# A change to a kernel

A Trainium2 kernel in raw Bass. Each change is traced through the code before it is run; then its result is given, and at the end why.

## The inputs

From the reference program:

~~~python
kernel_name = 'mk_decoder_postln_d1_seqx_r8_a3f4e9'
~~~

The reference program's inputs, by name, type and shape:

~~~text
x: float32 [4, 256, 256]
ctx_2048: float32 [4, 256, 256]
L0_attn_Wq1: float32 [256, 128]
L0_attn_Wq2: float32 [128, 512]
L0_attn_Wk1: float32 [256, 128]
L0_attn_Wk2: float32 [128, 512]
L0_attn_Wv: float32 [256, 512]
L0_attn_Wo: float32 [512, 256]
L0_attn_norm_w: float32 [512]
L0_ffn_w_gate: float32 [1024, 256]
L0_ffn_w_up: float32 [1024, 256]
L0_ffn_w_down: float32 [256, 1024]
~~~

## The kernel

This version passes the check below. Parts that the changes do not touch are left out, as marked.

~~~python
from contextlib import ExitStack
import concourse.bass as bass
from concourse import mybir
F32 = mybir.dt.float32
F32R = mybir.dt.float32r
ALU = mybir.AluOpType
ACT = mybir.ActivationFunctionType
AX_X = mybir.AxisListType.X
P = 128
B = 4
T = 256
TT = T // P
E = 256
EC = E // P
HD = 128
C = 512
CC = C // P
H = 8
D = T // H
Q = P // D
HP = H // 2
F = 1024
FC = F // P
FP = FC // 2
RMS_EPS = 1e-6
LN_EPS = 1e-5
STACK = 3 * D
# ... lines 28 to 51 stand in the diff
        def sb(name, shape, dt=F32):
            return stack.enter_context(nc.sbuf_tensor(name, shape, dt))
        def sem(name):
            return stack.enter_context(nc.semaphore(name))
        def halves(name, shape):
            return sb(name + "_hi", shape, F32R), sb(name + "_lo", shape, F32R)
        w_low = halves("w_low", [P, 2, EC, HD])
        w_high = halves("w_high", [P, 2, C])
        w_v = halves("w_v", [P, EC, C])
        w_o = halves("w_o", [P, CC, E])
        w_gate = halves("w_gate", [P, EC, F])
        w_up = halves("w_up", [P, EC, F])
        w_down = halves("w_down", [P, FC, E])
        prob = sb("prob", [P, H, EC, E])
        raw = prob[:, :, :, :].rearrange("p (s h) c e -> p s (h c e)", s=4)
        normw = sb("normw", [P, CC])
        res_i = sb("res_i", [P, 2, TT, E])
        res = sb("res", [P, B, TT, E])
        xt_raw = sb("xt_raw", [P, 2, EC, T])
        xt = halves("xt", [P, 2, EC, T])
        low = halves("low", [P, 2, T])
        tan = sb("tan", [P, CC, T])
        dec = sb("dec", [P, CC, T])
# ... lines 75 to 79 left out
        x1_h = halves("x1_h", [P, TT, E])
        ctx_t = sb("ctx_t", [P, B, EC, T])
# ... lines 82 to 98 left out
        rms = sb("rms", [P, TT])
# ... lines 100 to 105 left out
        in_xt = [sem("in_xt0"), sem("in_xt1")]
        in_x = [sem("in_x0"), sem("in_x1")]
        in_ctx, in_ctxt = sem("in_ctx"), sem("in_ctxt")
        in_low, in_high, in_v, in_o, in_norm = (sem(n) for n in ("in_low", "in_high", "in_v", "in_o", "in_norm"))
        in_ffn = [sem(f"in_ffn{c}") for c in range(6)]
        low_w_hi, low_w_lo = sem("low_w_hi"), sem("low_w_lo")
        high_w_hi, high_w_lo = sem("high_w_hi"), sem("high_w_lo")
        v_w_hi, v_w_lo = sem("v_w_hi"), sem("v_w_lo")
        o_scaled, o_w_hi, o_w_lo = sem("o_scaled"), sem("o_w_hi"), sem("o_w_lo")
        ffn_w_hi, ffn_w_lo = sem("ffn_w_hi"), sem("ffn_w_lo")
        xt_hi, xt_lo = sem("xt_hi"), sem("xt_lo")
        consts, const_v = sem("consts"), sem("const_v")
        low_done, low_hi, low_lo = sem("low_done"), sem("low_hi"), sem("low_lo")
        value_done, decay_done, query_done = sem("value_done"), sem("decay_done"), sem("query_done")
        tan1, tan2, dec_done, kv_done = sem("tan1"), sem("tan2"), sem("dec_done"), sem("kv_done")
        state_done, qtan, silu_done, out_done = sem("state_done"), sem("qtan"), sem("silu_done"), sem("out_done")
        sq_done, o_hi, o_lo = sem("sq_done"), sem("o_hi"), sem("o_lo")
        squares_done, sq_turned, ms_done, rms_done = sem("squares_done"), sem("sq_turned"), sem("ms_done"), sem("rms_done")
        mixed_done = sem("mixed_done")
        added = [sem(f"added{n}") for n in range(3)]
        bn_done = [sem(f"bn_done{n}") for n in range(3)]
        mv_done = [sem(f"mv_done{n}") for n in range(3)]
        ve_done = [sem(f"ve_done{n}") for n in range(3)]
        rstd_done = [sem(f"rstd_done{n}") for n in range(3)]
        normed = [sem(f"normed{n}") for n in range(3)]
        ctx_hi, ctx_lo, ctx_stacked = sem("ctx_hi"), sem("ctx_lo"), sem("ctx_stacked")
        x1_hi, x1_lo, x_stacked, x_moved = sem("x1_hi"), sem("x1_lo"), sem("x_stacked"), [sem("x_moved0"), sem("x_moved1")]
        x_out = sem("x_out")
        scores_done, top_done, top_turned = sem("scores_done"), sem("top_done"), sem("top_turned")
        neg_hi, neg_lo, neg_stacked = sem("neg_hi"), sem("neg_lo"), sem("neg_stacked")
        shifted_done, exp_done, sums_done, context_done = sem("shifted_done"), sem("exp_done"), sem("sums_done"), sem("context_done")
        sum_turned, inv_done, inv_spread, weighed = sem("sum_turned"), sem("inv_done"), sem("inv_spread"), sem("weighed")
        x_turned, x2_hi, x2_lo = sem("x_turned"), sem("x2_hi"), sem("x2_lo")
        hidden_done, gtan, gate_done, g_done = sem("hidden_done"), sem("gtan"), sem("gate_done"), sem("g_done")
        g_hi, g_lo, down_done = sem("g_hi"), sem("g_lo"), sem("down_done")
        stored = sem("stored")
        freed_by = {"value": kv_done, "decay": tan1, "query": silu_done, "scores": top_done,
# ... lines 143 to 154 stand in the diff
                    held[n % len(ring)] = step
                    n += 1
# ... lines 157 to 163 stand in the diff
        def _(sp):
            out_v = out.rearrange("b (t p) e -> b p t e", p=P)
            def load_xt(b):
                if b >= 2:
                    sp.wait_ge(xt_lo, b - 1)
                sp.dma_start(xt_raw[:, b % 2, :, :].rearrange("p c t -> p (c t)"), xT[b]).then_inc(in_xt[b % 2], 16)
            def load_x(b):
                if b >= 2:
                    sp.wait_ge(x_out, 16 * (b - 1))
                    sp.wait_ge(x1_lo, b - 1)
                sp.dma_start(res_i[:, b % 2, :, :].rearrange("p t e -> p (t e)"), x[b]).then_inc(in_x[b % 2], 16)
            def load_ctx(b):
                if b >= 1:
                    sp.wait_ge(ctx_lo, b)
                sp.dma_start(ctx_raw[:, :, :].rearrange("p t e -> p (t e)"), ctx[b]).then_inc(in_ctx, 16)
            def stack_rows(dst, parts, b, done):
                for n, src in enumerate(parts):
                    to = dst[n * D:(n + 1) * D, :, :].rearrange("p (j t) e -> p j (t e)", j=Q)
                    sp.dma_start(to.bitcast(F32), src[:, :, :].rearrange("p t e -> p (t e)").bitcast(F32)).then_inc(done, 16)
            def stack_ctx(b):
                sp.wait_ge(ctx_hi, b + 1)
                sp.wait_ge(ctx_lo, b + 1)
                if b >= 1:
                    sp.wait_ge(shifted_done, HP * b)
                stack_rows(c_stack, (ctx_h[0], ctx_h[1], ctx_h[0]), b, ctx_stacked)
            def stack_x(b):
                sp.wait_ge(x1_hi, b + 1)
                sp.wait_ge(x1_lo, b + 1)
                if b >= 1:
                    sp.wait_ge(shifted_done, HP * b)
                stack_rows(x_stack, (x1_h[0], x1_h[0], x1_h[1]), b, x_stacked)
            def move_x(b):
                sp.wait_ge(normed[0], b + 1)
                sp.dma_start(x1_dram[b], res_i[:, b % 2, :, :].rearrange("p t e -> p (t e)")).then_inc(x_out, 16)
                sp.wait_ge(x_out, 16 * (b + 1))
                sp.dma_start(res[:, b, :, :].rearrange("p t e -> p (t e)"),
                             x1_dram[b].rearrange("(d j) e -> j d e", j=Q)).then_inc(x_moved[b % 2], 16)
            def stack_max(b):
                for n, ready in ((0, neg_hi), (1, neg_lo)):
                    sp.wait_ge(ready, b + 1)
                    if b >= 1 and n == 0:
                        sp.wait_ge(shifted_done, HP * b)
                    row = x_stack[STACK + n:STACK + n + 1, :, :].rearrange("p h (c m) -> p (h c) m", c=EC)
                    sp.dma_start(row.bitcast(F32), neg[n][:, :].bitcast(F32)).then_inc(neg_stacked, 16)
            def load_ffn(c):
                slot = c % 4
                if c < 4:
                    sp.wait_ge([low_w_lo, high_w_lo, v_w_lo, o_w_lo][c], 1)
                else:
                    sp.wait_ge(ffn_w_lo, c - 3)
                sp.dma_start(raw[:, slot, :], w_ffn[:, c, :]).then_inc(in_ffn[c], 16)
# ... lines 215 to 256 stand in the diff
            def product(dst, weights, moving, terms, last=None):
                n = 0
                for term in terms:
                    for wn, xn in ((0, 0), (0, 1), (1, 0)):
                        ins = nc.tensor.matmul(dst, weights[wn](term), moving[xn](term),
                                               start=(n == 0), stop=(n == 3 * len(terms) - 1))
                        n += 1
                return ins
            def low_proj(b, i):
                ps = place["low", b, i]
                pe.wait_ge(low_w_hi, 1)
                pe.wait_ge(low_w_lo, 1)
                pe.wait_ge(xt_hi, b + 1)
                pe.wait_ge(xt_lo, b + 1)
                for w in range(2):
                    ins = product(ps[:, w * T:(w + 1) * T], [lambda c, h=h: w_low[h][:, w, c, :] for h in (0, 1)],
                                  [lambda c, h=h: xt[h][:, b % 2, c, :] for h in (0, 1)], range(EC))
                ins.then_inc(low_done, 1)
            def value_proj(b, i):
                ps = place["value", b, i]
                pe.wait_ge(v_w_hi, 1)
                pe.wait_ge(v_w_lo, 1)
                for cc in range(CC):
                    ins = product(ps[:, cc, :], [lambda c, h=h: w_v[h][:, c, cc * P:(cc + 1) * P] for h in (0, 1)],
                                  [lambda c, h=h: xt[h][:, b % 2, c, :] for h in (0, 1)], range(EC))
                ins.then_inc(value_done, 1)
            def high_proj(kind, b, i):
                ps = place[kind, b, i]
# ... lines 285 to 289 left out
                for cc in range(CC):
                    ins = product(ps[:, cc, :], [lambda c, h=h: w_high[h][:, w, cc * P:(cc + 1) * P] for h in (0, 1)],
                                  [lambda c, h=h: low[h][:, w, :] for h in (0, 1)], range(1))
                ins.then_inc(done, 1)
            def squares(b, i):
                ps = place["squares", b, i]
# ... lines 296 to 298 left out
                for cc in range(CC):
                    for j in range(Q):
                        ins = nc.tensor.matmul(ps[j * D:(j + 1) * D, 0:TT * D], ones[:, :], sq[:, cc, :, j, :],
                                               start=(cc == 0), stop=(cc == CC - 1))
                ins.then_inc(squares_done, 1)
            def mixed(b, i):
                ps = place["mixed", b, i]
# ... lines 306 to 327 left out
            def shifted(b, i):
                ps = place["shifted", b, i]
                pe.wait_ge(neg_stacked, 32 * (b + 1))
                for h in range(2):
                    for c in range(EC):
                        ins = nc.tensor.matmul(ps[:, 2 * h + c, :], c_stack[0:ROWS, 2 * i + h, c * P:(c + 1) * P],
                                               x_stack[0:ROWS, 2 * i + h, :], start=True, stop=True)
                ins.then_inc(shifted_done, 1)
            def sums(b, i):
                ps = place["sums", b, i]
                pe.wait_ge(exp_done, HP * (b + 1))
                for n in range(TT * EC):
                    t, c = n // EC, n % EC
                    for j in range(Q):
                        ins = nc.tensor.matmul(ps[j * D:(j + 1) * D, 0:E], pick[:, t, :], prob[:, TT * j + t, c, :],
                                               start=(n == 0), stop=(n == TT * EC - 1))
                ins.then_inc(sums_done, 1)
            def context(b, i):
                ps = place["context", b, i]
                if b == 0:
                    pe.wait_ge(in_ctxt, 16)
                for t in range(TT):
                    for c in range(EC):
                        for j in range(Q):
                            first = t * P + j * D
                            ins = nc.tensor.matmul(ps[j * D:(j + 1) * D, t * E:(t + 1) * E],
# ... lines 354 to 356 left out
            def turn_x(b, i):
                ps = place["turn_x", b, i]
                pe.wait_ge(normed[1], b + 1)
                for c in range(EC):
                    for t in range(TT):
                        ins = nc.tensor.transpose(ps[:, c * T + t * P:c * T + (t + 1) * P],
                                                  res[:, b, t, c * P:(c + 1) * P], ident[:, :])
                ins.then_inc(x_turned, 1)
            def hidden(b, i):
                ps = place["hidden", b, i]
# ... lines 367 to 370 left out
                for n, w in enumerate((w_gate, w_up)):
                    for k in range(2):
                        first = (2 * i + k) * P
                        ins = product(ps[:, 2 * n + k, :], [lambda c, h=h: w[h][:, c, first:first + P] for h in (0, 1)],
                                      [lambda c, h=h: x2t[h][:, c, :] for h in (0, 1)], range(EC))
                ins.then_inc(hidden_done, 1)
            def down(b, i):
                ps = place["down", b, i]
                if b == 0:
# ... lines 380 to 402 stand in the diff
                if b >= 1:
                    act.wait_ge(query_done, b)
                nc.scalar.activation(low[0][:, :, :], ps[:, :].rearrange("p (w t) -> p w t", w=2), ACT.Copy).then_inc(low_hi, 1)
            def decay(b, i):
                ps = place["decay", b, 0]
                act.wait_ge(decay_done, b + 1)
                if b >= 1:
                    act.wait_ge(squares_done, b)
                if b == 0:
                    act.wait_ge(const_v, 1)
# ... lines 413 to 418 stand in the diff
                if b >= 1:
                    act.wait_ge(out_done, b)
                nc.scalar.activation(gat[:, :, :], ps[:, :, :], ACT.Tanh, scale=0.5).then_inc(qtan, 1)
            def outputs(b, i):
                act.wait_ge(out_done, b + 1)
                act.wait_ge(kv_done, b + 1)
                act.wait_ge(dec_done, b + 1)
                nc.scalar.activation(tan[:, :, :], dec[:, :, :], ACT.Square).then_inc(sq_done, 1)
                if b >= 1:
                    act.wait_ge(mixed_done, b)
                nc.scalar.activation(o[0][:, :, :], dec[:, :, :], ACT.Copy).then_inc(o_hi, 1)
            def negate(b, i):
# ... lines 431 to 433 left out
                nc.scalar.activation(neg[0][:, :], place["turn_max", b, 0][0:2 * H, 0:P], ACT.Copy, scale=-1.0).then_inc(neg_hi, 1)
            def exp(b, i):
                act.wait_ge(shifted_done, HP * b + i + 1)
# ... lines 437 to 441 left out
                nc.scalar.activation(prob[:, 2 * i:2 * i + 2, :, :].rearrange("p h c e -> p (h c) e"),
                                     place["shifted", b, i][:, :, :], ACT.Exp, scale=ATT_SCALE).then_inc(exp_done, 1)
            def x2_high(b, i):
                act.wait_ge(x_turned, b + 1)
                if b >= 1:
                    act.wait_ge(hidden_done, FP * b)
                nc.scalar.activation(x2t[0][:, :, :], place["turn_x", b, 0][:, :].rearrange("p (c t) -> p c t", c=EC),
                                     ACT.Copy).then_inc(x2_hi, 1)
            def gate(b, i):
                n = FP * b + i
                act.wait_ge(hidden_done, n + 1)
                if n >= 2:
                    act.wait_ge(g_lo, n - 1)
                    act.wait_ge(g_hi, n - 1)
                nc.scalar.activation(gu[:, n % 2, :].rearrange("p (k t) -> p k t", k=2),
                                     place["hidden", b, i][:, 0:2, :], ACT.Tanh, scale=0.5).then_inc(gtan, 1)
            def g_high(b, i):
# ... lines 459 to 473 stand in the diff
            nc.vector.memset(quarter[:, :], 0.25)
            nc.vector.memset(ones[:, :], 1.0).then_inc(const_v, 1)
            def split_xt(b, i):
                s = b % 2
# ... lines 478 to 493 stand in the diff
                                            w_high[0][:, :, :], ALU.subtract).then_inc(high_w_lo, 1)
# ... lines 495 to 500 stand in the diff
                nc.vector.tensor_tensor(low[1][:, :, :], ps[:, :].rearrange("p (w t) -> p w t", w=2), low[0][:, :, :],
                                        ALU.subtract).then_inc(low_lo, 1)
# ... lines 503 to 514 stand in the diff
                dve.wait_ge(dec_done, b + 1)
                dve.wait_ge(kv_done, b + 1)
                for cc in range(CC):
                    nc.vector.tensor_tensor_scan(hid[:, cc, :], dec[:, cc, :], hid[:, cc, :], 0.0, ALU.mult,
                                                 ALU.subtract).then_inc(state_done, 1)
            def silu(b, i):
                dve.wait_ge(qtan, b + 1)
                nc.vector.scalar_tensor_tensor(out=gat[:, :, :], in0=gat[:, :, :], scalar=1.0, in1=place["query", b, 0][:, :, :],
                                               op0=ALU.add, op1=ALU.mult).then_inc(silu_done, 1)
                dve.wait_ge(silu_done, b + 1)
                dve.wait_ge(state_done, CC * (b + 1))
                for cc in range(CC):
                    ins = nc.vector.tensor_tensor(dec[:, cc, :].rearrange("p (t d j) -> p t j d", t=TT, j=Q),
                                                  gat[:, cc, :].rearrange("p (t j d) -> p t j d", t=TT, j=Q),
                                                  hid[:, cc, :].rearrange("p (t j d) -> p t j d", t=TT, j=Q), ALU.mult)
                ins.then_inc(out_done, 1)
            def turn_squares(b, i):
# ... lines 532 to 535 left out
            def norm_stats(n, b, tile):
                if b >= 1:
                    dve.wait_ge(mv_done[n], TT * b)
                for t in range(TT):
                    nc.vector.bn_stats(bn[:, n, t, :], tile[:, t, :]).then_inc(bn_done[n], 1)
                if b >= 1:
                    dve.wait_ge(normed[n], b)
                for t in range(TT):
                    dve.wait_ge(bn_done[n], TT * b + t + 1)
                    nc.vector.bn_aggr(mv[:, n, t, :], bn[:, n, t, :]).then_inc(mv_done[n], 1)
            def norm_apply(n, b, tile):
                dve.wait_ge(rstd_done[n], b + 1)
                for t in range(TT):
                    ins = nc.vector.tensor_scalar(tile[:, t, :], tile[:, t, :], mv[:, n, t, 0:1], rstd[:, n, t:t + 1],
                                                  ALU.subtract, ALU.mult)
                ins.then_inc(normed[n], 1)
            def add_mixed(b, i):
# ... lines 553 to 555 left out
                x_i = res_i[:, b % 2, :, :]
                for t in range(TT):
                    ins = nc.vector.scalar_tensor_tensor(out=x_i[:, t, :], in0=place["mixed", b, 0][:, t * E:(t + 1) * E],
                                                         scalar=rms[:, t:t + 1], in1=x_i[:, t, :],
                                                         op0=ALU.mult, op1=ALU.add)
                ins.then_inc(added[0], 1)
                dve.wait_ge(added[0], b + 1)
                norm_stats(0, b, x_i)
# ... lines 564 to 575 stand in the diff
                    dve.wait_ge(top_turned, b)
                nc.vector.tensor_reduce(top[:, 2 * i:2 * i + 2, :].rearrange("p h c -> p (h c)"),
                                        place["scores", b, i][:, :, :], AX_X, ALU.max).then_inc(top_done, 1)
            def negate_rest(b, i):
                dve.wait_ge(neg_hi, b + 1)
                if b >= 1:
                    dve.wait_ge(neg_stacked, 32 * b)
                nc.vector.scalar_tensor_tensor(out=neg[1][:, :], in0=place["turn_max", b, 0][0:2 * H, 0:P], scalar=-1.0,
                                               in1=neg[0][:, :], op0=ALU.mult, op1=ALU.subtract).then_inc(neg_lo, 1)
            def spread(b, i):
# ... lines 586 to 588 left out
                nc.vector.transpose(sum_t[:, :, :].rearrange("p a c -> p (a c)"), place["sums", b, 0][:, 0:E]).then_inc(sum_turned, 1)
# ... lines 590 to 594 left out
                if b >= 1:
                    dve.wait_ge(added[1], b)
                for t in range(TT):
                    nc.vector.transpose(inv_b[:, t, :].rearrange("p (a c) -> p a c", c=32),
                                        inv[:, t, :].unsqueeze(2).to_broadcast([P, E // 32, 32])).then_inc(inv_spread, 1)
            def weigh(b, i):
                dve.wait_ge(context_done, b + 1)
                dve.wait_ge(inv_spread, TT * (b + 1))
                nc.vector.tensor_tensor(inv_b[:, :, :], place["context", b, 0][:, :].rearrange("p (t e) -> p t e", t=TT),
                                        inv_b[:, :, :], ALU.mult).then_inc(weighed, 1)
                dve.wait_ge(weighed, b + 1)
                dve.wait_ge(x_moved[b % 2], 16 * (b // 2 + 1))
                nc.vector.tensor_tensor(res[:, b, :, :], res[:, b, :, :], inv_b[:, :, :], ALU.add).then_inc(added[1], 1)
                dve.wait_ge(added[1], b + 1)
                norm_stats(1, b, res[:, b, :, :])
            def norm2(b, i):
                norm_apply(1, b, res[:, b, :, :])
            def x2_rest(b, i):
                dve.wait_ge(x2_hi, b + 1)
                nc.vector.tensor_tensor(x2t[1][:, :, :], place["turn_x", b, 0][:, :].rearrange("p (c t) -> p c t", c=EC),
                                        x2t[0][:, :, :], ALU.subtract).then_inc(x2_lo, 1)
            def gate(b, i):
                n = FP * b + i
                ps = place["hidden", b, i]
                v = gu[:, n % 2, :].rearrange("p (k t) -> p k t", k=2)
                dve.wait_ge(gtan, n + 1)
                nc.vector.scalar_tensor_tensor(out=v, in0=v, scalar=1.0, in1=ps[:, 0:2, :], op0=ALU.add,
                                               op1=ALU.mult).then_inc(gate_done, 1)
# ... lines 623 to 646 stand in the diff
            nc.gpsimd.memset(ident[:, :], 0.0).then_inc(consts, 1)
            nc.gpsimd.memset(power[:, :], -0.5).then_inc(consts, 1)
            pool.wait_ge(consts, 2)
            nc.gpsimd.affine_select(out=ident[:, :], in_=ident[:, :], compare_op=ALU.not_equal, fill=1.0, base=0,
                                    pattern=[[-1, P]], channel_multiplier=1).then_inc(consts, 1)
# ... lines 652 to 658 left out
            def same(out, in_):
                return nc.gpsimd.tensor_scalar(out, in_, 1.0, 0.0, ALU.mult, ALU.add)
            def split_ctx(b):
                pool.wait_ge(in_ctx, 16 * (b + 1))
                if b >= 1:
                    pool.wait_ge(ctx_stacked, stacks * b)
                same(ctx_h[0][:, :, :], ctx_raw[:, :, :]).then_inc(ctx_hi, 1)
                pool.wait_ge(ctx_hi, b + 1)
                nc.gpsimd.tensor_tensor(ctx_h[1][:, :, :], ctx_raw[:, :, :], ctx_h[0][:, :, :], ALU.subtract).then_inc(ctx_lo, 1)
# ... lines 668 to 677 left out
            def split_ffn(c):
                pool.wait_ge(in_ffn[c], 16)
                w = (w_gate, w_gate, w_up, w_up, w_down, w_down)[c]
                k = c % 2
                hi, lo = (x[:, k, :] if c < 4 else x[:, 4 * k:4 * k + 4, :].rearrange("p k n -> p (k n)") for x in w)
                same(hi, raw[:, c % 4, :]).then_inc(ffn_w_hi, 1)
                pool.wait_ge(ffn_w_hi, c + 1)
                nc.gpsimd.tensor_tensor(lo, raw[:, c % 4, :], hi, ALU.subtract).then_inc(ffn_w_lo, 1)
            def outputs(b, i):
                pool.wait_ge(o_hi, b + 1)
                if b >= 1:
                    pool.wait_ge(mixed_done, b)
                nc.gpsimd.tensor_tensor(o[1][:, :, :], dec[:, :, :], o[0][:, :, :], ALU.subtract).then_inc(o_lo, 1)
            def inv_root(out, var, factor, eps, ve_, done_ve, done, b):
                nc.gpsimd.tensor_scalar(ve_, var, factor, eps, ALU.mult, ALU.add).then_inc(done_ve, 1)
                pool.wait_ge(done_ve, b + 1)
                nc.gpsimd.tensor_tensor(out, ve_, power[:, :], ALU.pow).then_inc(done, 1)
            def rms_root(b, i):
                pool.wait_ge(sq_turned, b + 1)
                if b >= 1:
                    pool.wait_ge(added[0], b)
                inv_root(rms[:, :], sq_t[:, :, 0], 1.0 / C, 16 * RMS_EPS, ms[:, :], ms_done, rms_done, b)
            def norm_root(n, b):
                pool.wait_ge(mv_done[n], TT * (b + 1))
                if b >= 1:
                    pool.wait_ge(normed[n], b)
                inv_root(rstd[:, n, :], mv[:, n, :, 1], 1.0, LN_EPS, ve[:, n, :], ve_done[n], rstd_done[n], b)
            def g_rest(b, i):
                n = FP * b + i
# ... lines 707 to 725 stand in the diff
    import concourse.bacc as bacc
    import numpy as np
    from concourse.bass_utils import run_bass_kernel_spmd
    def rows(w):
        return w.reshape(-1, P, w.shape[-1]).transpose(1, 0, 2).reshape(P, -1)
    def channels(z):
        return z.transpose(0, 2, 1).reshape(B, EC, P, T).transpose(0, 2, 1, 3).reshape(B, P, EC * T)
    def interleaved(z):
        return z.reshape(B, TT, Q, D, E).transpose(0, 3, 2, 1, 4).reshape(B, P, TT * E)
    x, c = np.asarray(x), np.asarray(ctx_2048)
    wq1, wk1, wq2, wk2, wv, wo, norm_w, gate, up, down = (np.asarray(w) for w in (
        L0_attn_Wq1, L0_attn_Wk1, L0_attn_Wq2, L0_attn_Wk2, L0_attn_Wv, L0_attn_Wo, L0_attn_norm_w,
        L0_ffn_w_gate, L0_ffn_w_up, L0_ffn_w_down))
    arrays = {
        "xT": channels(x),
        "x": interleaved(x),
        "ctx": interleaved(c),
        "ctxT": channels(c).transpose(1, 0, 2).reshape(P, B * EC * T),
# ... lines 744 to 754 left out
    x1_dram = nc.dram_tensor("x1_dram", (B, P, TT * E), F32, kind="Internal").ap()
# ... lines 756 to 758 left out
~~~

## The check

Each version is built for the chip and then run in the instruction-level simulator with its race detector on. The run must end, and the outputs must be finite and agree with the reference within bounds. A version can fail by a data race, a semaphore race, a deadlock, NaN or inf, wrong values, a read of memory that it has not written, or a refusal by the build. The simulator fills memory that was never written with NaN and refuses most reads of bytes that still belong to an earlier tile.

## Change 1, to the kernel above

~~~diff
--- before.py
+++ after.py
@@ -28,24 +28,75 @@
 ROWS = STACK + 2
 ATT_SCALE = float(D) ** -0.5
 PLAN = {
-    "mix": [0.0, 11.0, 22.0, 34.0],
-    "att": [18.0, 31.0, 44.0, 60.0],
-    "ffn": [46.0, 62.0, 80.0, 100.0],
+    "pe.low": ([0.0, 11.0, 22.0, 34.0], 1, 0.0),
+    "pe.decay": ([1.6, 12.6, 23.6, 35.6], 1, 0.0),
+    "pe.value": ([3.2, 14.2, 25.2, 37.2], 1, 0.0),
+    "pe.query": ([5.9, 16.9, 27.9, 39.9], 1, 0.0),
+    "pe.squares": ([14.0, 25.0, 36.0, 48.0], 1, 0.0),
+    "pe.mixed": ([15.0, 26.0, 37.0, 49.0], 1, 0.0),
+    "pe.scores": ([23.0, 36.0, 49.0, 65.0], 4, 1.0),
+    "pe.turn_max": ([28.0, 41.0, 54.0, 70.0], 1, 0.0),
+    "pe.shifted": ([32.0, 45.0, 58.0, 74.0], 4, 1.0),
+    "pe.sums": ([37.0, 50.0, 63.0, 79.0], 1, 0.0),
+    "pe.context": ([38.0, 51.0, 64.0, 80.0], 1, 0.0),
+    "pe.turn_x": ([43.0, 56.0, 69.0, 85.0], 1, 0.0),
+    "pe.hidden": ([46.0, 62.0, 80.0, 100.0], 4, 3.0),
+    "pe.down": ([59.0, 75.0, 93.0, 113.0], 2, 2.6),
+    "act.xt": ([-0.2, 10.8, 21.8, 33.8], 1, 0.0),
+    "act.low": ([1.4, 12.4, 23.4, 35.4], 1, 0.0),
+    "act.decay": ([3.0, 14.0, 25.0, 37.0], 1, 0.0),
+    "act.query": ([6.8, 17.8, 28.8, 40.8], 1, 0.0),
+    "act.outputs": ([11.0, 22.0, 33.0, 45.0], 1, 0.0),
+    "act.x1": ([20.0, 31.0, 42.0, 54.0], 1, 0.0),
+    "act.negate": ([29.0, 42.0, 55.0, 71.0], 1, 0.0),
+    "act.exp": ([33.0, 46.0, 59.0, 75.0], 4, 1.0),
+    "act.x2": ([44.0, 57.0, 70.0, 86.0], 1, 0.0),
+    "act.gate": ([49.0, 65.0, 83.0, 103.0], 4, 3.0),
+    "act.g": ([51.0, 67.0, 85.0, 105.0], 4, 3.0),
+    "dve.xt": ([0.0, 11.0, 22.0, 34.0], 1, 0.0),
+    "dve.low": ([1.7, 12.7, 23.7, 35.7], 1, 0.0),
+    "dve.recur": ([6.0, 17.0, 28.0, 40.0], 1, 0.0),
+    "dve.silu": ([7.0, 18.0, 29.0, 41.0], 1, 0.0),
+    "dve.squares": ([14.5, 25.5, 36.5, 48.5], 1, 0.0),
+    "dve.mixed": ([17.5, 28.5, 39.5, 51.5], 1, 0.0),
+    "dve.norm1": ([19.0, 30.0, 41.0, 53.0], 1, 0.0),
+    "dve.x1": ([20.1, 31.1, 42.1, 54.1], 1, 0.0),
+    "dve.max": ([24.0, 37.0, 50.0, 66.0], 4, 1.0),
+    "dve.negate": ([29.1, 42.1, 55.1, 71.1], 1, 0.0),
+    "dve.spread": ([38.0, 51.0, 64.0, 80.0], 1, 0.0),
+    "dve.weigh": ([40.0, 53.0, 66.0, 82.0], 1, 0.0),
+    "dve.norm2": ([42.0, 55.0, 68.0, 84.0], 1, 0.0),
+    "dve.x2": ([44.1, 57.1, 70.1, 86.1], 1, 0.0),
+    "dve.gate": ([49.5, 65.5, 83.5, 103.5], 4, 3.0),
+    "dve.down": ([65.0, 81.0, 99.0, 119.0], 2, 0.5),
+    "dve.norm3": ([66.5, 82.5, 100.5, 120.5], 1, 0.0),
+    "pool.outputs": ([9.0, 20.0, 31.0, 43.0], 1, 0.0),
+    "pool.rms": ([14.8, 25.8, 36.8, 48.8], 1, 0.0),
+    "pool.norm1": ([18.0, 29.0, 40.0, 52.0], 1, 0.0),
+    "pool.ctx": ([3.0, 30, 42.0, 60.0], 1, 0.0),
+    "pool.norm2": ([41.0, 54.0, 67.0, 83.0], 1, 0.0),
+    "pool.g": ([51.5, 67.5, 85.5, 105.5], 4, 3.0),
+    "pool.norm3": ([66.0, 82.0, 100.0, 120.0], 1, 0.0),
+    "pool.weights": ([10.0], 6, 3.0),
+    "sp.xt": ([-1, 1.0, 20.0, 30.0], 1, 0.0),
+    "sp.ctx": ([2.0, 26, 39, 56], 1, 0.0),
+    "sp.x": ([1.5, 10.0, 30.0, 42.0], 1, 0.0),
+    "sp.weights": ([6.0], 6, 2.0),
+    "sp.ctx_t": ([12.0], 1, 0.0),
+    "sp.stack_ctx": ([8.0, 37.0, 54.0, 75.0], 1, 0.0),
+    "sp.stack_x": ([20.5, 38.0, 55.0, 76.0], 1, 0.0),
+    "sp.move_x": ([21.0, 32.0, 43.0, 55.0], 1, 0.0),
+    "sp.stack_max": ([31.0, 44.0, 60.0, 83.0], 1, 0.0),
+    "sp.store": ([70.0, 90.0, 101.0, 120.0], 1, 0.0),
 }
-def in_order(steps):
+def in_order(engine):
     out = []
-    for phase, at, name, parts, each in steps:
-        for b in range(B):
-            for i in range(parts):
-                out.append((PLAN[phase][b] + at + i * each, len(out), name, b, i))
+    for name, (starts, parts, each) in PLAN.items():
+        if name.split(".")[0] == engine:
+            for b, start in enumerate(starts):
+                for i in range(parts):
+                    out.append((start + i * each, len(out), name.split(".")[1], b, i))
     return [(name, b, i) for _, _, name, b, i in sorted(out)]
-PE_STEPS = [
-    ("mix", 0.0, "low", 1, 0), ("mix", 3.2, "value", 1, 0), ("mix", 1.6, "decay", 1, 0),
-    ("mix", 5.9, "query", 1, 0), ("mix", 14.0, "squares", 1, 0), ("mix", 15.0, "mixed", 1, 0),
-    ("att", 5.0, "scores", HP, 1.0), ("att", 10.0, "turn_max", 1, 0), ("att", 14.0, "shifted", HP, 1.0),
-    ("att", 19.0, "sums", 1, 0), ("att", 20.0, "context", 1, 0), ("att", 25.0, "turn_x", 1, 0),
-    ("ffn", 0.0, "hidden", FP, 3.0), ("ffn", 13.0, "down", 1, 0),
-]
 PAIR_KINDS = ("value", "decay", "query", "scores", "shifted", "hidden")
 def decoder_layer(nc, xT, x, ctx, ctxT, w1, w2, wv, wo, norm, w_ffn, out, x1_dram):
     with ExitStack() as stack:
@@ -143,12 +194,11 @@
                     "shifted": exp_done, "hidden": g_done, "low": low_lo, "squares": sq_turned,
                     "mixed": added[0], "turn_max": neg_lo, "sums": sum_turned, "context": weighed,
                     "turn_x": x2_lo, "down": added[2]}
-        parts_of = {s[2]: s[3] for s in PE_STEPS}
         place, before = {}, {}
         for ring, kinds in ((pair, True), (single, False)):
             held = [None] * len(ring)
             n = 0
-            for step in in_order(PE_STEPS):
+            for step in in_order("pe"):
                 if (step[0] in PAIR_KINDS) == kinds:
                     place[step] = ring[n % len(ring)]
                     before[step] = held[n % len(ring)]
@@ -157,7 +207,7 @@
         def wait_freed(pe, step):
             if before[step] is not None:
                 kind, b, i = before[step]
-                pe.wait_ge(freed_by[kind], parts_of[kind] * b + i + 1)
+                pe.wait_ge(freed_by[kind], PLAN["pe." + kind][1] * b + i + 1)
         stacks = 16 * 3
         block = stack.enter_context(nc.Block())
         @block.sync
@@ -215,42 +265,21 @@
             def store(b):
                 sp.wait_ge(normed[2], b + 1)
                 sp.dma_start(out_v[b], res[:, b, :, :]).then_inc(stored, 16)
+            def load_ctx_t(b):
+                sp.dma_start(ctx_t[:, :, :, :].rearrange("p b c t -> p (b c t)"), ctxT).then_inc(in_ctxt, 16)
             sp.dma_start(raw[:, 0, 0:2 * EC * HD], w1).then_inc(in_low, 16)
             load_xt(0)
             sp.dma_start(raw[:, 1, :], w2).then_inc(in_high, 16)
             sp.dma_start(raw[:, 2, :], wv).then_inc(in_v, 16)
-            load_xt(1)
             sp.dma_start(normw[:, :], norm).then_inc(in_norm, 16)
             sp.dma_start(raw[:, 3, :], wo).then_inc(in_o, 16)
-            load_x(0)
-            load_ctx(0)
-            stack_ctx(0)
-            load_ffn(0)
-            load_xt(2)
-            load_ffn(1)
-            load_ffn(2)
-            load_x(1)
-            load_ffn(3)
-            sp.dma_start(ctx_t[:, :, :, :].rearrange("p b c t -> p (b c t)"), ctxT).then_inc(in_ctxt, 16)
-            load_ffn(4)
-            load_ffn(5)
-            stack_x(0)
-            load_ctx(1)
-            load_xt(3)
-            move_x(0)
-            load_x(2)
-            stack_max(0)
-            for b in range(1, B):
-                stack_ctx(b)
-                stack_x(b)
-                if b + 1 < B:
-                    load_ctx(b + 1)
-                move_x(b)
-                if b + 2 < B:
-                    load_x(b + 2)
-                stack_max(b)
-            for b in range(B):
-                store(b)
+            do = {"xt": load_xt, "x": load_x, "ctx": load_ctx, "ctx_t": load_ctx_t, "stack_ctx": stack_ctx,
+                  "stack_x": stack_x, "move_x": move_x, "stack_max": stack_max, "store": store}
+            for kind, b, i in in_order("sp"):
+                if kind == "weights":
+                    load_ffn(i)
+                elif (kind, b) != ("xt", 0):
+                    do[kind](b)
             sp.wait_ge(stored, 16 * B)
         @block.tensor
         def _(pe):
@@ -380,23 +409,34 @@
                     pe.wait_ge(ffn_w_lo, 6)
                 pe.wait_ge(g_hi, FP * (b + 1))
                 pe.wait_ge(g_lo, FP * (b + 1))
-                for t in range(TT):
-                    ins = product(ps[:, t * E:(t + 1) * E], [lambda c, h=h: g[h][:, c, t * P:(t + 1) * P] for h in (0, 1)],
-                                  [lambda c, h=h: w_down[h][:, c, :] for h in (0, 1)], range(FC))
-                ins.then_inc(down_done, 1)
+                product(ps[:, 0:E], [lambda c, h=h: g[h][:, c, i * P:(i + 1) * P] for h in (0, 1)],
+                        [lambda c, h=h: w_down[h][:, c, :] for h in (0, 1)], range(FC)).then_inc(down_done, 1)
             do = {"low": low_proj, "value": value_proj, "squares": squares, "mixed": mixed, "scores": scores,
                   "turn_max": turn_max, "shifted": shifted, "sums": sums, "context": context,
                   "turn_x": turn_x, "hidden": hidden, "down": down,
                   "decay": lambda b, i: high_proj("decay", b, i), "query": lambda b, i: high_proj("query", b, i)}
-            for kind, b, i in in_order(PE_STEPS):
+            for kind, b, i in in_order("pe"):
                 wait_freed(pe, (kind, b, i))
                 do[kind](b, i)
         @block.scalar
         def _(act):
-            act.wait_ge(in_high, 16)
-            nc.scalar.activation(w_high[0][:, :, :], raw[:, 1, :].rearrange("p (w n) -> p w n", w=2), ACT.Copy).then_inc(high_w_hi, 1)
-            act.wait_ge(in_v, 16)
-            nc.scalar.activation(w_v[0][:, :, :], raw[:, 2, :].rearrange("p (c n) -> p c n", c=EC), ACT.Copy).then_inc(v_w_hi, 1)
+            def xt_high(b, i):
+                s = b % 2
+                act.wait_ge(in_xt[s], 16 * (b // 2 + 1))
+                if b >= 2:
+                    act.wait_ge(value_done, b - 1)
+                    act.wait_ge(low_done, b - 1)
+                nc.scalar.activation(xt[0][:, s, :, :], xt_raw[:, s, :, :], ACT.Copy).then_inc(xt_hi, 1)
+                if b == 0:
+                    act.wait_ge(in_high, 16)
+                    nc.scalar.activation(w_high[0][:, :, :], raw[:, 1, :].rearrange("p (w n) -> p w n", w=2), ACT.Copy).then_inc(high_w_hi, 1)
+                    act.wait_ge(in_v, 16)
+                    nc.scalar.activation(w_v[0][:, :, :], raw[:, 2, :].rearrange("p (c n) -> p c n", c=EC), ACT.Copy).then_inc(v_w_hi, 1)
+            def x1_high(b, i):
+                act.wait_ge(normed[0], b + 1)
+                if b >= 1:
+                    act.wait_ge(x_stacked, stacks * b)
+                nc.scalar.activation(x1_h[0][:, :, :], res_i[:, b % 2, :, :], ACT.Copy).then_inc(x1_hi, 1)
             def low_high(b, i):
                 ps = place["low", b, 0]
                 act.wait_ge(low_done, b + 1)
@@ -413,6 +453,12 @@
                 nc.scalar.activation(tan[:, :, :], ps[:, :, :], ACT.Tanh, scale=0.5).then_inc(tan1, 1)
                 act.wait_ge(tan1, b + 1)
                 nc.scalar.activation(tan[:, :, :], tan[:, :, :], ACT.Tanh, bias=quarter[:, 0:1], scale=0.25).then_inc(tan2, 1)
+                act.wait_ge(tan2, b + 1)
+                if b >= 1:
+                    act.wait_ge(o_lo, b)
+                    act.wait_ge(o_hi, b)
+                    act.wait_ge(sq_done, b)
+                nc.scalar.activation(dec[:, :, :], tan[:, :, :], ACT.Copy, bias=0.5, scale=0.5).then_inc(dec_done, 1)
             def query(b, i):
                 ps = place["query", b, 0]
                 act.wait_ge(query_done, b + 1)
@@ -459,15 +505,12 @@
                 n = FP * b + i
                 act.wait_ge(g_done, n + 1)
                 if b >= 1:
-                    act.wait_ge(down_done, b)
+                    act.wait_ge(down_done, TT * b)
                 nc.scalar.activation(g[0][:, 2 * i:2 * i + 2, :], gu[:, n % 2, :].rearrange("p (k t) -> p k t", k=2),
                                      ACT.Copy).then_inc(g_hi, 1)
-            steps = [("mix", 1.4, "low", 1, 0), ("mix", 3.0, "decay", 1, 0), ("mix", 6.8, "query", 1, 0),
-                     ("mix", 11.0, "outputs", 1, 0), ("att", 11.0, "negate", 1, 0), ("att", 15.0, "exp", HP, 1.0),
-                     ("att", 26.0, "x2", 1, 0), ("ffn", 3.0, "gate", FP, 3.0), ("ffn", 5.0, "g", FP, 3.0)]
-            do = {"low": low_high, "decay": decay, "query": query, "outputs": outputs, "negate": negate,
+            do = {"xt": xt_high, "x1": x1_high, "low": low_high, "decay": decay, "query": query, "outputs": outputs, "negate": negate,
                   "exp": exp, "x2": x2_high, "gate": gate, "g": g_high}
-            for kind, b, i in in_order(steps):
+            for kind, b, i in in_order("act"):
                 do[kind](b, i)
         @block.vector
         def _(dve):
@@ -478,16 +521,8 @@
                 dve.wait_ge(in_xt[s], 16 * (b // 2 + 1))
                 if b >= 2:
                     dve.wait_ge(value_done, b - 1)
-                nc.vector.tensor_copy(xt[0][:, s, :, :], xt_raw[:, s, :, :]).then_inc(xt_hi, 1)
                 dve.wait_ge(xt_hi, b + 1)
                 nc.vector.tensor_tensor(xt[1][:, s, :, :], xt_raw[:, s, :, :], xt[0][:, s, :, :], ALU.subtract).then_inc(xt_lo, 1)
-            raw_low = raw[:, 0, 0:2 * EC * HD].rearrange("p (w n) -> p w n", w=2)
-            low_view = [w[:, :, :, :].rearrange("p w c n -> p w (c n)") for w in w_low]
-            dve.wait_ge(in_low, 16)
-            nc.vector.tensor_copy(low_view[0], raw_low).then_inc(low_w_hi, 1)
-            dve.wait_ge(low_w_hi, 1)
-            nc.vector.tensor_tensor(low_view[1], raw_low, low_view[0], ALU.subtract).then_inc(low_w_lo, 1)
-            def split_early(b, i):
                 if b == 0:
                     dve.wait_ge(high_w_hi, 1)
                     nc.vector.tensor_tensor(w_high[1][:, :, :], raw[:, 1, :].rearrange("p (w n) -> p w n", w=2),
@@ -495,6 +530,12 @@
                     dve.wait_ge(v_w_hi, 1)
                     nc.vector.tensor_tensor(w_v[1][:, :, :], raw[:, 2, :].rearrange("p (c n) -> p c n", c=EC),
                                             w_v[0][:, :, :], ALU.subtract).then_inc(v_w_lo, 1)
+            raw_low = raw[:, 0, 0:2 * EC * HD].rearrange("p (w n) -> p w n", w=2)
+            low_view = [w[:, :, :, :].rearrange("p w c n -> p w (c n)") for w in w_low]
+            dve.wait_ge(in_low, 16)
+            nc.vector.tensor_copy(low_view[0], raw_low).then_inc(low_w_hi, 1)
+            dve.wait_ge(low_w_hi, 1)
+            nc.vector.tensor_tensor(low_view[1], raw_low, low_view[0], ALU.subtract).then_inc(low_w_lo, 1)
             def low_rest(b, i):
                 ps = place["low", b, 0]
                 dve.wait_ge(low_hi, b + 1)
@@ -503,12 +544,7 @@
             def recur(b, i):
                 dve.wait_ge(tan2, b + 1)
                 if b >= 1:
-                    dve.wait_ge(state_done, CC * b)
                     dve.wait_ge(out_done, b)
-                    dve.wait_ge(o_lo, b)
-                    dve.wait_ge(o_hi, b)
-                    dve.wait_ge(sq_done, b)
-                nc.vector.tensor_scalar(dec[:, :, :], tan[:, :, :], 0.5, 0.5, ALU.mult, ALU.add).then_inc(dec_done, 1)
                 dve.wait_ge(value_done, b + 1)
                 nc.vector.scalar_tensor_tensor(out=hid[:, :, :], in0=tan[:, :, :], scalar=1.0, in1=place["value", b, 0][:, :, :],
                                                op0=ALU.subtract, op1=ALU.mult).then_inc(kv_done, 1)
@@ -564,12 +600,9 @@
             def norm1(b, i):
                 x_i = res_i[:, b % 2, :, :]
                 norm_apply(0, b, x_i)
-                dve.wait_ge(normed[0], b + 1)
-                if b >= 1:
-                    dve.wait_ge(x_stacked, stacks * b)
-                nc.vector.tensor_copy(x1_h[0][:, :, :], x_i).then_inc(x1_hi, 1)
+            def x1_rest(b, i):
                 dve.wait_ge(x1_hi, b + 1)
-                nc.vector.tensor_tensor(x1_h[1][:, :, :], x_i, x1_h[0][:, :, :], ALU.subtract).then_inc(x1_lo, 1)
+                nc.vector.tensor_tensor(x1_h[1][:, :, :], res_i[:, b % 2, :, :], x1_h[0][:, :, :], ALU.subtract).then_inc(x1_lo, 1)
             def maximum(b, i):
                 dve.wait_ge(scores_done, HP * b + i + 1)
                 if b >= 1:
@@ -623,24 +656,19 @@
                 dve.wait_ge(gate_done, n + 1)
                 nc.vector.tensor_tensor(v, v, ps[:, 2:4, :], ALU.mult).then_inc(g_done, 1)
             def add_down(b, i):
-                dve.wait_ge(down_done, b + 1)
+                dve.wait_ge(down_done, TT * b + i + 1)
                 dve.wait_ge(normed[1], b + 1)
-                nc.vector.scalar_tensor_tensor(out=res[:, b, :, :], in0=place["down", b, 0][:, :].rearrange("p (t e) -> p t e", t=TT),
-                                               scalar=0.5, in1=res[:, b, :, :], op0=ALU.mult, op1=ALU.add).then_inc(added[2], 1)
-                dve.wait_ge(added[2], b + 1)
-                norm_stats(2, b, res[:, b, :, :])
+                nc.vector.scalar_tensor_tensor(out=res[:, b, i, :], in0=place["down", b, i][:, 0:E], scalar=0.5,
+                                               in1=res[:, b, i, :], op0=ALU.mult, op1=ALU.add).then_inc(added[2], 1)
+                if i == TT - 1:
+                    dve.wait_ge(added[2], TT * (b + 1))
+                    norm_stats(2, b, res[:, b, :, :])
             def norm3(b, i):
                 norm_apply(2, b, res[:, b, :, :])
-            steps = [("mix", 0.0, "xt", 1, 0), ("mix", 0.5, "early", 1, 0), ("mix", 1.7, "low", 1, 0), ("mix", 6.0, "recur", 1, 0),
-                     ("mix", 7.0, "silu", 1, 0), ("mix", 14.5, "turn_squares", 1, 0), ("mix", 17.5, "add_mixed", 1, 0),
-                     ("mix", 19.0, "norm1", 1, 0), ("att", 6.0, "max", HP, 1.0), ("att", 11.1, "negate", 1, 0),
-                     ("att", 20.0, "spread", 1, 0), ("att", 22.0, "weigh", 1, 0), ("att", 24.0, "norm2", 1, 0),
-                     ("att", 26.1, "x2", 1, 0), ("ffn", 3.5, "gate", FP, 3.0), ("ffn", 19.0, "add_down", 1, 0),
-                     ("ffn", 20.5, "norm3", 1, 0)]
-            do = {"xt": split_xt, "early": split_early, "low": low_rest, "recur": recur, "silu": silu, "turn_squares": turn_squares,
-                  "add_mixed": add_mixed, "norm1": norm1, "max": maximum, "negate": negate_rest, "spread": spread,
-                  "weigh": weigh, "norm2": norm2, "x2": x2_rest, "gate": gate, "add_down": add_down, "norm3": norm3}
-            for kind, b, i in in_order(steps):
+            do = {"xt": split_xt, "low": low_rest, "recur": recur, "silu": silu, "squares": turn_squares,
+                  "mixed": add_mixed, "x1": x1_rest, "norm1": norm1, "max": maximum, "negate": negate_rest, "spread": spread,
+                  "weigh": weigh, "norm2": norm2, "x2": x2_rest, "gate": gate, "down": add_down, "norm3": norm3}
+            for kind, b, i in in_order("dve"):
                 do[kind](b, i)
         @block.gpsimd
         def _(pool):
@@ -707,19 +735,11 @@
                 pool.wait_ge(g_hi, n + 1)
                 nc.gpsimd.tensor_tensor(g[1][:, 2 * i:2 * i + 2, :], gu[:, n % 2, :].rearrange("p (k t) -> p k t", k=2),
                                         g[0][:, 2 * i:2 * i + 2, :], ALU.subtract).then_inc(g_lo, 1)
-            def weights(b, i):
-                if b == 0:
-                    for c in range(2 * i, 2 * i + 2):
-                        split_ffn(c)
             split_wo()
-            split_ctx(0)
-            steps = [("mix", 9.0, "outputs", 1, 0), ("mix", 10.0, "weights", 3, 6), ("mix", 14.8, "rms", 1, 0), ("mix", 18.0, "norm1", 1, 0),
-                     ("att", 4.0, "ctx", 1, 0), ("att", 23.0, "norm2", 1, 0), ("ffn", 5.5, "g", FP, 3.0),
-                     ("ffn", 20.0, "norm3", 1, 0)]
             do = {"outputs": outputs, "rms": rms_root, "norm1": lambda b, i: norm_root(0, b),
                   "norm2": lambda b, i: norm_root(1, b), "norm3": lambda b, i: norm_root(2, b), "g": g_rest,
-                  "weights": weights, "ctx": lambda b, i: split_ctx(b + 1) if b + 1 < B else None}
-            for kind, b, i in in_order(steps):
+                  "weights": lambda b, i: split_ffn(i), "ctx": lambda b, i: split_ctx(b)}
+            for kind, b, i in in_order("pool"):
                 do[kind](b, i)
 def kernel(x, ctx_2048, L0_attn_Wq1, L0_attn_Wq2, L0_attn_Wk1, L0_attn_Wk2, L0_attn_Wv, L0_attn_Wo,
            L0_attn_norm_w, L0_ffn_w_gate, L0_ffn_w_up, L0_ffn_w_down):
~~~

### Trace

1. Hunks, in the diff's order.
 - `PLAN` becomes a table of start times per engine step. `in_order(engine)` sorts by (start + i*each, table order). `PE_STEPS` goes.
 - `parts_of` goes. `wait_freed` uses `PLAN["pe." + kind][1]`, so `down` counts 2 parts against `added[2]`.
 - SP: the hand-written load order is replaced by `in_order("sp")`. `load_ctx_t` is new.
 - PE: `down` makes one product per step (i = 0, 1), each incrementing `down_done`.
 - ACT: new `xt_high` (also `w_high[0]`, `w_v[0]`) and `x1_high`. `decay` also writes `dec`. `g_high` waits on `TT * b`.
 - DVE: `xt[0]`, `x1_h[0]` and `dec` writes are removed; `recur` loses four waits; `x1_rest` is new; `add_down` works per half.
 - Pool: `weights` has 6 parts; `ctx` runs as `split_ctx(b)` for b = 0..3.

2. Does `dec` on ACT keep its guards? For b >= 1, `decay` waits `o_lo`, `o_hi`, `sq_done` at b before writing `dec`. Those cover the Pool reader and the two ACT readers of the former `dec`. `outputs` waited `out_done`, and `silu` waited `state_done`, so the scan reads and the `silu` write are behind them too. The value is Copy(0.5*tan + 0.5), the same as before; ScalarE takes immediate scale and bias. The tan read is behind `act.wait_ge(tan2, b + 1)`. Closed.

3. `recur` drops `state_done` and the `o_*` waits. It now writes only `hid`, whose last reader is the product in `silu`, signalled by `out_done`; `dve.wait_ge(out_done, b)` stays. The scan reads `dec` behind `dec_done`. `tan` is rewritten by `outputs` only after `kv_done` and `dec_done`, and by the next `decay` only after `squares_done`. Closed.

4. `xt[0]` on ACT: `act.wait_ge(in_xt[s], ...)`, then `value_done` and `low_done` at b-1 before slot reuse. `xt[1]` on DVE waits `xt_hi`, which carries the same facts. `load_xt(b)` waits `xt_lo` at b-1, which follows `xt_hi`. For `x1_h`, ACT waits `normed[0]` and `x_stacked` 48*b; DVE's `x1_h[1]` waits `x1_hi`. `load_x` waits `x1_lo`, which follows the ACT read. Closed.

5. `down` halves. At b=0, `down_done` reaches 1, 2; `add_down(0,0)` waits 1, `add_down(0,1)` waits 2. At b=3 the waits are 7 and 8. `added[2]` counts 2 per b; the statistics wait `TT * (b + 1)`; `wait_freed` expects 2*b+i+1. `g_high` at b=1 waits 2. Pool's `g[1]` write follows `g_hi`, which follows that wait. Counts agree.

6. SP order, sorted by hand: xt1 1, x0 1.5, ctx0 2, w0 6, w1 8, stack_ctx0 8, x1 10, w2 10, w3 12, ctx_t 12, w4 14, w5 16, xt2 20, stack_x0 20.5, move0 21, ctx1 26, xt3 30, x2 30, stack_max0 31, move1 32, stack_ctx1 37, stack_x1 38, ctx2 39, x3 42, move2 43, stack_max1 44, stack_ctx2 54, stack_x2 55, move3 55, ctx3 56, stack_max2 60, store0 70, stack_ctx3 75, stack_x3 76, stack_max3 83, store1 90, store2 101, store3 120.

7. Does SP block early? w4 waits `ffn_w_lo` 1. Pool reaches weights 0 (10) after ctx0 (3) and outputs0 (9), which need only loads already issued; w5 needs Pool weights 1 (13), likewise. stack_x0 needs `x1_lo` 1 from DVE at 20.1. stack_ctx1 needs `ctx_lo` 2 (Pool 30, loaded at SP 26) and `shifted_done` 4, which needs stack_max0, earlier at 31. No stop for b=0 or b=1.

8. Middle trip, move3 at SP 55: it waits `normed[0]` 4, from DVE norm1 b=3 at 53. Ahead of that on DVE stand max b=2 at 50 to 53, needing the stacks of batch 2. Those are at SP 54 and 55, and the tie at 55 goes to `sp.stack_x`, listed before `sp.move_x`. stack_x2 needs `x1_lo` 3 (DVE 42.1) and `shifted_done` 8 (stack_max1 at 44). It passes, narrowly.

9. store0 at SP 70: can it block something that it needs? `store(0)` waits `sp.wait_ge(normed[2], 1)`. Its only increment is in `norm3(0)`, DVE key 66.5. DVE keys near it: down0 65 and 65.5, max(3,0) 66.0, weigh2 66.0, norm3_0 66.5, max(3,1) 67. So max(3,0), from `"dve.max": ([24.0, 37.0, 50.0, 66.0], 4, 1.0)`, stands in front of norm3_0.

10. max(3,0) executes `dve.wait_ge(scores_done, HP * b + i + 1)` = 13. Score steps increment it 12 times for b = 0..2, so 13 comes from PE scores(3,0) at key 65. The body of `scores` is left out. The stacks are single buffers: `stack_ctx(b)` and `stack_x(b)` rewrite `c_stack` and `x_stack` after `shifted_done` reaches HP*b. `shifted` reads both and waits only `neg_stacked`, 32 per batch. The stacks' arrival is therefore likely awaited earlier on PE, and the first attention step there is `scores`. The unseen wait is inferred from this data flow: scores of batch 3 need stack_ctx3 and stack_x3.

11. Those are SP 75 and 76, after store0 at 70. SP's stream is in program order, so its wait on `normed[2]` holds back both DMAs. DVE is a strict FIFO by the Trainium skill's TensorE page, and its sequence is fixed by the code, so norm3_0 cannot pass max(3,0). The cycle is: SP store(0) → DVE norm3(0) → DVE max(3,0) → PE scores(3,0) → SP stack_ctx(3), behind store(0).

12. Is there another route to `normed[2]` 1 or `scores_done` 13? `normed[2]` is incremented only by `norm_apply(2, ...)`, first for b=0. `scores_done` has no other printed source. In the previous version every store stood after the loop over b with the last stack_max, so this edge is new. Timing cannot break it, since both orders are static.

13. The rest, briefly. `x_out` has one DMA in flight per move. `in_ctx` loads are separated by `ctx_lo`. `ctx_stacked` batches are separated because split_ctx(b) waits 48*b. The raw slots c < 4 keep their `*_w_lo` waits. ACT `exp` has left-out lines that the diff does not alter.

14. Weighing: the moved buffers and the new counts hold. The fault met first, and on every schedule, is the circular wait of steps 9 to 11: batch 3's stacks are queued behind the store of batch 0. Steps 7 and 8 show no stop before it. The one unprinted link is the wait inside `scores`, which the single-buffered stacks make necessary. The forecast is a deadlock, with SP, DVE and PE stopped before any output is stored.

Verdict before the run: it deadlocks (chance of passing: 4 in 100).

### Result

The version failed with a semaphore race.

~~~text
SemaphoreRace: DVE (I-2289) waits for semaphore $179 x_moved1 >= 16, which can be met by SP (I-105) (incremented it to 16) and also by SP (I-147) (incremented it to 32): on hardware the wait may pass after either.
~~~

## Trying a fix

DVE's `weigh(1)` waits for `x_moved1` at 16. SP I-105 is `move_x(1)`; I-147 is `move_x(3)`, which makes 32. `move_x(3)` waits for `normed[0]` at 4, but in `PLAN` `dve.norm1` and `dve.weigh` tie at 53.0 and norm1 is listed first, so `norm1(3)` precedes `weigh(1)`. The new SP order also puts `move_x(3)` before `stack_max(2)`, whose `neg_lo` wait formerly ordered it. The increment is thus, to the detector, ordered neither after the wait nor after the first transfer's increment. A wait on SP for the earlier count supplies that order whatever the keys; it covers `move_x(2)` too. Two static cycles lie behind: steps 9 to 11, and, likely with two single slots, `sums(2)` and `sums(3)` waiting for `add_down`, keyed behind `spread`. Both are mended through `PLAN`.

~~~diff
--- before.py
+++ after.py
@@ -69,5 +69,5 @@
     "dve.x2": ([44.1, 57.1, 70.1, 86.1], 1, 0.0),
     "dve.gate": ([49.5, 65.5, 83.5, 103.5], 4, 3.0),
-    "dve.down": ([65.0, 81.0, 99.0, 119.0], 2, 0.5),
+    "dve.down": ([63.0, 79.0, 99.0, 119.0], 2, 0.5),
     "dve.norm3": ([66.5, 82.5, 100.5, 120.5], 1, 0.0),
     "pool.outputs": ([9.0, 20.0, 31.0, 43.0], 1, 0.0),
@@ -88,5 +88,5 @@
     "sp.move_x": ([21.0, 32.0, 43.0, 55.0], 1, 0.0),
     "sp.stack_max": ([31.0, 44.0, 60.0, 83.0], 1, 0.0),
-    "sp.store": ([70.0, 90.0, 101.0, 120.0], 1, 0.0),
+    "sp.store": ([84.0, 90.0, 101.0, 120.0], 1, 0.0),
 }
 def in_order(engine):
@@ -247,4 +247,6 @@
                 sp.dma_start(x1_dram[b], res_i[:, b % 2, :, :].rearrange("p t e -> p (t e)")).then_inc(x_out, 16)
                 sp.wait_ge(x_out, 16 * (b + 1))
+                if b >= 2:
+                    sp.wait_ge(x_moved[b % 2], 16 * (b // 2))
                 sp.dma_start(res[:, b, :, :].rearrange("p t e -> p (t e)"),
                              x1_dram[b].rearrange("(d j) e -> j d e", j=Q)).then_inc(x_moved[b % 2], 16)
~~~

`move_x(3)` now starts its second transfer only after `x_moved1` holds 16, so 32 cannot stand in for it; that wait needs nothing but an issued DMA. Store 0 at 84 follows `stack_max(3)` at 83. `add_down` at 63 and 79 precedes `spread` at 64 and 80, so both halves free their slots before `sums` and `context` need them. The remaining risk is a wait in a left-out line or a further cycle; a pass is likely. Chance of passing: 80 in 100.

The patched version passed the check.

The run confirms that the patched version has no race or deadlock in the simulator; it was not run on a chip. The wait cures the race: `move_x(3)` can no longer fill in for `move_x(1)`. No run tested the two `PLAN` hunks alone; the two single slots and the wait in `scores` are guesses at left-out lines.

## Why change 1 failed

A later increment is safe if ordered after the wait, or after the increments that it counted, a point settled from the tools' source. Before the change, `stack_max(2)` gave the first order, through `negate(2)` at 55.1, behind `weigh(1)`.

The trace in hindsight. Step 8 went wrong. It took up "move3 at SP 55" and asked only whether SP would stop, never which DVE wait shares its semaphore. It also put all of max b=2 ahead of norm1 b=3, but the part at 53.0 ties and is listed later, so only those at 50.0 to 52.0 precede it. Step 13 checked `x_out` and omitted `x_moved`, and step 14 weighed the version without it.

The run reported the race and no deadlock. Step 14 was therefore wrong to call the circular wait the fault met first on every schedule. It is likely real, with the wait inside `scores` unprinted. The patched version lacks it, with store 0 at 84.0, after `stack_x` at 76.0.

Step 5 matched the counts of the `down` halves but did not ask where `add_down` stands on DVE against `spread`. Whether that order stops the kernel depends on the number of single slots, which is not printed. With two, PE would stop at `sums(2)`, keyed 63.0, before `scores(3,0)` at 65.0, so the stop of steps 9 to 11 would not be the first.

To carry over. When a change reorders the steps of any engine, take each wait on a semaphore that more than one instruction increments, and check that every increment which the wait did not count is ordered after the wait, or after the increments that the wait counted, with ties in a sorted schedule resolved by hand. A deadlock found late in the schedule does not end the search for an earlier race.
